# A change to a kernel

A Trainium2 kernel in Tile for eight cores. Each change is traced through the code before it is run; then its result is given, and at the end why.

## The inputs

From the reference program:

~~~python
kernel_name = 'mk_audio_tower_d1_tok_audfeat512_r4_ef332b'
~~~

The reference program's inputs, by name, type and shape, before any split over the cores:

~~~text
x: bfloat16 [8, 375, 23]
L0_tok_W: bfloat16 [128, 115]
L0_tok_b: bfloat16 [128]
L0_attn_ln_g: bfloat16 [128]
L0_attn_ln_b: bfloat16 [128]
L0_attn_w_qkv: bfloat16 [128, 1536]
L0_attn_w_out: bfloat16 [512, 128]
L0_attn_b_out: bfloat16 [128]
L0_attn_w_res: bfloat16 [8, 1, 33, 1]
L0_ffn_positions: bfloat16 [128, 128]
L0_ffn_scales: bfloat16 [128]
L0_ffn_value_weight: bfloat16 [128, 128, 128]
L0_ffn_out_W: bfloat16 [128, 128]
L0_ffn_out_b: bfloat16 [128]
~~~

## The kernel

This version passes the check below. Parts that the changes do not touch are left out, as marked.

~~~python
import ml_dtypes
import numpy as np
import concourse.bass as bass
from concourse import mybir
from concourse.kernels.custom_comms.operand import get_peer_info
from concourse.libnrt import ArmIdentity
F = mybir.dt.float32
B = mybir.dt.bfloat16
H = mybir.dt.float16
ACT = mybir.ActivationFunctionType
ALU = mybir.AluOpType
AX = mybir.AxisListType
PAD = 13
N = 384
NTOK = 2968.0
EPS = 1e-5
HALVES = (slice(0, 64), slice(64, 128))
def input_shard_spec():
    return {"x": (("core_a", "core_b", "hbm"), None, None)}
def kernel(tc, ins, outs):
    nc = tc.nc
    out = outs[0]
    GROUP = [list(range(8))]
    PA = {ArmIdentity(k, n=128).logical: ArmIdentity(k, n=128).pa for k in range(128)}
    v, s, g, pe, sp = nc.vector, nc.scalar, nc.gpsimd, nc.tensor, nc.sync
# ... lines 26 to 41 left out
    sdram = nc.inline_tensor(sn, name="stab")
    def mm(o, l, r, start=True, stop=True, **k):
        return pe.matmul(o, l, r, start=start, stop=stop, **k)
    def quad(o, l, r, pairs, start=True, stop=True):
        for j, p in enumerate(pairs):
            for sl in HALVES:
                mm(o[sl, j, :], l(sl, p), r(sl, p), start=start, stop=stop, skip_group_check=True)
    ENG = mybir.EngineType
    with (
        nc.allow_low_precision(reason="fp32 inside, rounded once on output"),
        tc.manual_schedule(engines={ENG.SP, ENG.PE, ENG.DVE, ENG.Activation, ENG.Pool}),
        tc.sbuf_pool(name="cst", bufs=1) as cp,
        tc.sbuf_pool(name="wk", bufs=3) as wp,
        tc.sbuf_pool(name="pk", bufs=4) as kp,
        tc.sbuf_pool(name="yk", bufs=6) as yp,
        tc.psum_pool(name="psa", bufs=3) as pa,
        tc.psum_pool(name="psb", bufs=3) as pb,
        tc.psum_pool(name="psc", bufs=1) as pc,
        tc.tile_pool(name="dr", bufs=1, space=bass.MemoryType.DRAM) as dp,
    ):
        cnt = [0]
        def T(shape, dt, name):
            return cp.tile(shape, dt, name=name)
        def ps(name, shape=(128, 512), dt=F, tag="w"):
            cnt[0] += 1
            pool = {"w": pa, "y": pb, "z": pc, "j": pc}[tag]
            return pool.tile(list(shape), dt, name=f"{name}_{cnt[0]}", tag=tag)
        s.preload_act_table_set("natural_log_exp_and_others")
        xw = T([128, 3, 115], B, "xw")
        xin = ins["x"]
        sp.dma_start(out=xw[PAD:128, 0, :], in_=bass.AP(xin, 0, [[23, 115], [1, 115]]))
        sp.dma_start(out=xw[:, 1:3, :], in_=bass.AP(xin, 115 * 23, [[23, 128], [128 * 23, 2], [1, 115]]))
        tokW = T([128, 115], B, "tokW")
        s.dma_start(out=tokW[:], in_=ins["L0_tok_W"][:])
        cols = T([128, 3], B, "cols")
        s.dma_start(out=cols[:, 0:1], in_=ins["L0_tok_b"][:].unsqueeze(1))
        wqkv = T([128, 1536], B, "wqkv")
        sp.dma_start(out=wqkv[:], in_=ins["L0_attn_w_qkv"][:])
        pos = T([128, 128], B, "pos")
        sp.dma_start(out=pos[:], in_=ins["L0_ffn_positions"][:])
        oW = T([128, 128], B, "oW")
        sp.dma_start(out=oW[:], in_=ins["L0_ffn_out_W"][:])
        sel2 = T([32, 3], F, "sel2")
        sp.dma_start(out=sel2[:], in_=sdram[:])
        ct = T([128, 258], B, "ct")
        sp.dma_start(out=ct[:], in_=cdram[:])
        colg = T([128, 2], B, "colg")
        sp.dma_start(out=colg[:, 0:1], in_=ins["L0_attn_ln_g"][:].unsqueeze(1))
        sp.dma_start(out=colg[:, 1:2], in_=ins["L0_attn_ln_b"][:].unsqueeze(1))
        wres = T([8, 33], B, "wres")
        sp.dma_start(out=wres[:], in_=ins["L0_attn_w_res"][:].rearrange("h a k b -> h (a k b)"))
# ... lines 93 to 96 left out
        ident = T([128, 128], B, "ident")
# ... lines 98 to 105 left out
        idf = T([128, 128], F, "idf")
# ... lines 107 to 110 left out
        for sl in HALVES:
# ... lines 112 to 120 left out
        epsc = T([128, 3], F, "epsc")
# ... lines 122 to 124 left out
        mone = T([128, 1], F, "mone")
# ... lines 126 to 128 left out
        V = T([128, 8, 16, 128], B, "V")
        gat = T([128, 3, 8, 128], B, "gat")
        blk = T([8, 8, 64], B, "blk")
        g.affine_select(
            blk[:], onesb[0:8, 0:64].unsqueeze(1).to_broadcast([8, 8, 64]), [[-1, 8], [0, 64]], ALU.is_equal, 0.0,
            base=0, channel_multiplier=1,
        )
        sel = T([128, 24, 16, 8], B, "sel")
        selv = sel[:].rearrange("p a i j -> p a (i j)")
        idx = ident[:].rearrange("p (j d) -> p d j", d=16)
        idn = ident[:].rearrange("p (i g) -> p g i", g=8)
        cen = T([128, 128], B, "cen")
        g.tensor_scalar(cen[:], ident[:], -1.0 / 128, None, ALU.add)
        for i in range(13):
            g.tensor_copy(sel[:, 0:16, i, :], idx)
        jk = [None]
        def warm(n):
            for _ in range(n):
                if jk[0] is None:
                    jk[0] = ps("junk", tag="j")
                mm(jk[0][:, 0:128], wsrc[:, 0:128], wsrc[:, 0:128], skip_group_check=True)
        warm(28)
        HF = 192
        pT = ps("pT", (128, 512), B)
        pe.transpose(pT[0:115, 0:128], xw[:, 0, :], ident[:])
        pe.transpose(pT[0:115, 384:512], tokW[:], ident[:])
        for t in (1, 2):
            pe.transpose(pT[0:115, t * 128 : (t + 1) * 128], xw[:, t, :], ident[:])
        wxT = T([115, 512], B, "wxT")
        v.tensor_copy(wxT[:], pT[0:115, :])
# ... lines 159 to 195 left out
        mm(psm[:], arow[:], sel2[:])
        mkq = T([128, 4, 2, 128], B, "mkq")
        mqk = T([128, 4, 2, 128], B, "mqk")
        pwm = []
        for a, b in ((4, 0), (0, 4)):
            for q, sl in enumerate(HALVES):
                pw = ps("pw", (128, 4, 128), tag="y") if len(pwm) < 3 else ps("pw", (128, 4, 128), tag="z")
                for p in range(4):
                    mm(pw[:, p, :], wT[sl, a + p, :], wT[sl, b + p, :])
                pwm.append(pw)
        bn = T([128, 5], F, "bn")
        v.tensor_copy(bn[:, 3:4], psm[:, 0:1])
        v.tensor_scalar(bn[:, 0:1], psm[:, 0:1], psm[:, 1:2], EPS, ALU.mult, ALU.add)
        s.activation(bn[:, 1:2], psm[:, 2:3], ACT.Ln, bias=bn[:, 0:1])
        s.activation(bn[:, 2:3], bn[:, 1:2], ACT.Exp, scale=-0.5)
        for dst, q, pw in ((mkq, 0, pwm[0]), (mkq, 1, pwm[1])):
            s.copy(dst[:, :, q, :], pw[:])
        warm(16)
        hn = T([128, N], H, "hn")
        pht = [ps("pht", (128, 128), H) for t in range(3)]
        for t in range(3):
            v.tensor_scalar(
                hn[:, t * 128 : (t + 1) * 128], hr[:, t * 128 : (t + 1) * 128], bn[:, 3:4], bn[:, 2:3],
                ALU.subtract, ALU.mult,
            )
            pe.transpose(pht[t][:], hn[:, t * 128 : (t + 1) * 128], idh[:])
        wout = T([128, 4, 128], B, "wout")
        g.tensor_copy(wout[0:1, 0, 0:1], arow[0:1, 0:1])
        gf = T([128, 3], F, "gf")
        g.tensor_copy(gf[:, 0:2], colg[:])
# ... lines 226 to 228 left out
        sp.dma_start(out=wout[:], in_=ins["L0_attn_w_out"][:].rearrange("(a p) c -> p a c", p=128))
        wzd = dp.tile([8, 287], B, name="wzd")
        toep = T([128, 8, 160], B, "toep")
        g.tensor_copy(wz[:, 127:160], wres[:, ::-1])
        sp.dma_start(out=wzd[:], in_=wz[:])
        wzt = wzd[:]
        rows = T([128, 3, 128], B, "rows")
        sp.dma_start(out=rows[:, 0, :], in_=ins["L0_attn_b_out"][:].partition_broadcast(128))
        sp.dma_start(out=rows[:, 1, :], in_=ins["L0_ffn_scales"][:].partition_broadcast(128))
        sp.dma_start(out=rows[:, 2, :], in_=ins["L0_ffn_out_b"][:].partition_broadcast(128))
        sp.dma_start(out=toep[:], in_=bass.AP(wzt.tensor, wzt.offset, [[1, 128], [287, 8], [1, 160]]))
# ... lines 240 to 247 left out
        def lns(t):
            v.bn_stats(st6[:, t, :], pht[t][:])
        def lna(t):
            v.bn_aggr(mv[:, t, :], st6[:, t, :])
            s.activation(lw[:, t : t + 1], mv[:, t, 1:2], ACT.Ln, bias=epsc[:, 1:2], scale=1.0 + EPS)
            s.activation(lw[:, 3 + t : 4 + t], lw[:, t : t + 1], ACT.Exp, scale=-0.5)
        def lnx(t):
            v.tensor_scalar(xn[:, t, :], pht[t][:], mv[:, t, 0:1], lw[:, 3 + t : 4 + t], ALU.subtract, ALU.mult)
        lns(0), lna(0), lns(1), lna(1), lnx(0), lns(2), lna(2), lnx(1), lnx(2)
        s.copy(mqk[:, :, 0, :], pwm[2][:])
        s.copy(mqk[:, :, 1, :], pwm[3][:])
        posT = T([128, 128], B, "posT")
        pos0 = T([128, 128], B, "pos0")
        posq = T([128, 128], B, "posq")
        posb = T([128, 128], F, "posb")
        oWT = T([128, 128], B, "oWT")
        pf_ = ps("pT3", (128, 256), B, tag="y")
        pe.transpose(pf_[:, 0:128], pos[:], ident[:])
        pe.transpose(pf_[:, 128:256], oW[:], ident[:])
        warm(20)
        pxl = ps("pxl", (128, 64), tag="z")
        for t in range(3):
            mm(pxl[:], xn[:, t, :], ct[:, t * 64 : (t + 1) * 64], start=t == 0, stop=t == 2)
        xl = T([128, 64], B, "xl")
        v.scalar_tensor_tensor(xl[:], pxl[:], gf[:, 2:3], cntb[:], ALU.mult, ALU.add)
        hs = T([128, 3, 128], F, "hs")
        for t in range(3):
            s.copy(hs[:, t, :], pht[t][:])
        s.activation(lw[:, 6:9], mv[:, :, 1], ACT.Ln, bias=epsc[:, 0:1])
        s.activation(lw[:, 9:12], lw[:, 6:9], ACT.Exp, scale=-0.5)
        s.copy(pos0[:], pf_[:, 0:128])
        s.copy(oWT[:], pf_[:, 128:256])
        hx = T([128, 3, 128], F, "hx")
        def hx_t(t):
            g.tensor_scalar(hx[:, t, :], hs[:, t, :], mv[:, t, 0:1], lw[:, 9 + t : 10 + t], ALU.subtract, ALU.mult)
        hx_t(0)
        pxT = ps("pxT", (128, N), B)
# ... lines 285 to 299 left out
        for q, sl in enumerate(HALVES):
# ... lines 301 to 318 left out
        U = T([128, 4, 128], H, "U")
# ... lines 320 to 323 left out
        a1 = T([128, 4, N], B, "a1")
        resT = T([128, 4, N], B, "resT")
        P_ = {}
        def tl(t):
            return slice(t * 128, (t + 1) * 128)
        def pv_mm(t):
            P_["v", t] = ps("pv", tag="j" if t == 1 else "w")
            mm(P_["v", t][:], xnR[:, tl(t)], wqkv[:, 1024:1536])
        def pv_ev(t):
            s.copy(vt[:, t, :], P_["v", t][:])
        def p3_mm(p):
            P_["3", p] = ps("p3", (128, N))
            mm(P_["3", p][:], hm[:, tl(p)], xnR[:])
        def p3_mx(p):
            v.tensor_reduce(m3[:, p : p + 1], P_["3", p][:], axis=AX.X, op=ALU.max, negate=True)
        def p3_ex(p):
            s.activation(
                e3r[:, p, :], P_["3", p][:], ACT.Exp, bias=m3[:, p : p + 1], accum_out=m3[:, 4 + p : 5 + p]
            )
        def e3_T(t):
            P_["e3", t] = ps("p3t", (128, 512), B)
            for p in range(4):
                pe.transpose(P_["e3", t][:, tl(p)], e3r[:, p, tl(t)], ident[:])
        def e3_ev(t, e):
            (s.copy if e else v.tensor_copy)(e3[:, t, :], P_["e3", t][:])
        def w3_mm(ps_):
            if "w3" not in P_:
                P_["w3"] = ps("pw3", (128, 4, 64))
            for p in ps_:
                for t in range(3):
                    for q, sl in enumerate(HALVES):
                        c0 = p * 128 + q * 64
                        mm(P_["w3"][sl, p, :], vt[:, t, c0 : c0 + 64], e3[:, t, c0 : c0 + 64], start=t == 0,
                           stop=t == 2, skip_group_check=True)
        def u_mm():
            P_["u"] = ps("pu0", (128, 4, 128))
            quad(P_["u"], lambda sl, p: w3[sl, p, :], lambda sl, p: wout[sl, p, :], range(4))
        def u_ev():
            v.tensor_tensor(U[:], P_["u"][:], r3[:].unsqueeze(2).to_broadcast([128, 4, 128]), op=ALU.mult)
        def p1_mm(t):
            P_["1", t] = ps("p1")
            mm(P_["1", t][:], xnT[:, tl(t)], gm[:], stop=False, skip_group_check=True)
        def p1_mx(t):
            v.tensor_reduce(
                m1[:, t, :], P_["1", t][:].rearrange("p (a b) -> p a b", a=8), axis=AX.X, op=ALU.max, negate=True
            )
        def p1_T(ts_):
            jk[0] = None
            P_["m"] = ps("pm", (8, 256), tag="j")
            for k, t in enumerate(ts_):
                mm(P_["m"][:, k * 128 : (k + 1) * 128], m1[:, t, :], ident[:])
        def p1_Te(ts_):
            v.tensor_copy(
                m1T[:, ts_[0] : ts_[-1] + 1, :].rearrange("p a b -> p (a b)"), P_["m"][:, 0 : len(ts_) * 128]
            )
        def p1_sub(t):
            mm(P_["1", t][:], m1T[:, t, :], blk[:].rearrange("p a b -> p (a b)"), start=False, skip_group_check=True)
        def e1_ex(t):
            s.activation(e1[:, t, :], P_["1", t][:], ACT.Exp)
            e1_sum(t)
        def e1_sum(t):
            src_ = e1[:, t, :].rearrange("p (a b) -> p a b", a=8)
            w_ = 32
            while w_:
                g.tensor_tensor(sq1[:, t, :, 0:w_], src_[:, :, 0:w_], src_[:, :, w_ : 2 * w_], op=ALU.add)
                src_ = sq1[:, t]
                w_ //= 2
        def e1_rec(t):
            e1v = e1[:, t, :].rearrange("p (a b) -> p a b", a=8)
            v.reciprocal(sq1[:, t, :, 1:2], sq1[:, t, :, 0:1])
            g.tensor_tensor(e1v, e1v, sq1[:, t, :, 1:2].to_broadcast([128, 8, 64]), op=ALU.mult)
        def a1_T(t):
            P_["a", t] = ps("pa1", (128, 4, 128), B)
            for p in range(4):
                pe.transpose(P_["a", t][:, p, :], e1[:, t, tl(p)], ident[:])
        def a1_ev(t):
            v.tensor_copy(a1[:, :, tl(t)], P_["a", t][:])
        def cv_mm(p):
            pr = P_["c", p] = ps("pr", (128, N), tag="j")
            for t in range(3):
                lo_c = max(0, t * 128 - 16)
                hi_c = min(N, t * 128 + 144)
                q0 = lo_c - (t * 128 - 16)
                for q, sl in enumerate(HALVES):
                    c0 = p * 128 + q * 64
                    mm(pr[sl, lo_c:hi_c], vt[:, t, c0 : c0 + 64], toep[:, 2 * p + q, q0 : q0 + hi_c - lo_c],
                       start=t == 0, stop=t == 2, skip_group_check=True)
        def cv_ev(p):
            s.copy(resT[:, p, :], P_["c", p][:])
        def ro_mm(t):
            P_["o", t] = ps("po", (128, 128))
            mm(P_["o", t][:], idf[:], hx[:, t, :], stop=False)
            for p in range(4):
                mm(P_["o", t][:], resT[:, p, tl(t)], wout[:, p, :], start=False, stop=False)
        def fw_q():
            P_["q"] = ps("pq", (128, 256), tag="j")
            mm(P_["q"][:, 0:128], cen[:], pos0[:])
            mm(P_["q"][:, 128:256], onesb[:], posq[:])
        def fw_qe():
            s.mul(posT[:], P_["q"][:, 0:128], -2.0)
            s.copy(posb[:], P_["q"][:, 128:256])
            g.memset(gat[:], 0.0)
        bg = {
            "0A": lambda: (p3_mm(0), p1_mm(2), p3_mx(0)),
            "0G": lambda: (p3_mm(1), fw_q()),
            "0B": lambda: (p3_ex(0), fw_qe(), p1_mx(2)),
            "1A": lambda: (p1_T((2,)), p1_Te((2,)), p3_mx(1)),
            "1G": lambda: (p3_mm(2), p1_sub(2)),
            "1B": lambda: (e1_ex(2), p3_ex(1), e1_rec(0), p3_mx(2)),
            "2A": lambda: (p3_mm(3),),
            "2G": lambda: (cv_mm(0),),
            "2B": lambda: (p3_ex(2), cv_ev(0), e1_rec(1), p3_mx(3)),
            "3A": lambda: (cv_mm(1),),
            "3G": lambda: (a1_T(0),),
            "3B": lambda: (p3_ex(3), cv_ev(1), a1_ev(0)),
            "4A": lambda: (cv_mm(2), a1_T(1), e1_rec(2), a1_ev(1)),
            "4G": lambda: (e3_T(0), e3_T(1)),
            "4B": lambda: (e3_ev(0, 1), cv_ev(2), e3_ev(1, 0)),
            "5A": lambda: (e3_T(2), cv_mm(3), e3_ev(2, 0)),
            "5G": lambda: (w3_mm(range(4)),),
            "5B": lambda: (s.copy(w3[:], P_["w3"][:]), cv_ev(3), v.reciprocal(r3[:], m3[:, 4:8])),
            "6A": lambda: (a1_T(2), u_mm(), a1_ev(2), u_ev()),
            "6G": lambda: (ro_mm(0), ro_mm(1), ro_mm(2)),
        }
        p1_mm(0)
        p1_mm(1)
        p1_mx(0)
        p1_mx(1)
        pv_mm(0)
        pv_mm(1)
        pv_ev(0)
        pv_ev(1)
        v.reciprocal(sm[:, 8:12], sm[:, 4:8])
        rcol = T([128, 4, 2], H, "rcol")
        v.tensor_tensor(
            rcol[:],
            ct[:, 256:258].unsqueeze(1).to_broadcast([128, 4, 2]),
            sm[:, 8:12].unsqueeze(2).to_broadcast([128, 4, 2]),
            op=ALU.mult,
# ... lines 463 to 475 left out
        paT = ps("paT", (128, 4, 64), H, tag="y")
# ... lines 477 to 479 left out
        g.tensor_tensor(hx[:], hx[:], rows[:, 0:1, :].to_broadcast([128, 3, 128]), op=ALU.add)
        aT = T([128, 4, 64], H, "aT")
        s.copy(aT[:], paT[:])
        p1_T((0, 1))
        pv_mm(2)
        p1_Te((0, 1))
        PR = ((0, 1), (2, 3))
        G16 = T([128, 4, 64], H, "G16")
        pG = []
        for q in range(2):
            pg_ = ps("pG", (128, 2, 64), tag="y")
            quad(pg_, lambda sl, p: aT[sl, p, :], lambda sl, p: aT[sl, p, :], PR[q])
            pG.append(pg_)
        v.tensor_copy(G16[:, 0:2, :], pG[0][:])
        s.copy(G16[:, 2:4, :], pG[1][:])
        p1_sub(0)
        p1_sub(1)
        s.activation(posq[:], pos0[:], ACT.Square)
        pv_ev(2)
        e1_ex(0)
        e1_ex(1)
        pGG = []
        for q in range(2):
            pg_ = ps("pGG", (128, 2, 64), tag="y")
            quad(pg_, lambda sl, p: G16[sl, p, :], lambda sl, p: G16[sl, p, :], PR[q])
            pGG.append(pg_)
        g.tensor_copy(V[0:1, 0:8, 0, 0:1], cmg[0:1, 0:8].unsqueeze(2))
        vsrc = ins["L0_ffn_value_weight"]
        for a in range(8):
            sp.dma_start(
                out=V[:, a].rearrange("p d e -> p (d e)"),
                in_=bass.AP(vsrc, a * 16384, [[131072, 16], [2048, 8], [1, 2048]]),
            )
        pcm = ps("pcm", (128, 16), tag="z")
        mm(pcm[:], onesf[:], cmg[:])
        cv = T([128, 4], F, "cv")
        v.tensor_reduce(cv[:, 0:1], pcm[:], axis=AX.X, op=ALU.max)
        v.reciprocal(cv[:, 1:2], cv[:, 0:1])
        R = []
        gt = T([128, 4, 64], F, "gt")
        v.tensor_scalar(gt[:], G16[:], cv[:, 1:2], -3.5, ALU.mult, ALU.mult)
        v.tensor_tensor(cv[:, 3:4], cv[:, 1:2], cv[:, 1:2], op=ALU.mult)
        Y = []
        for q in range(2):
            y = yp.tile([128, 2, 64], H, name="Y", tag=f"Y{q}")
            s.activation(y[:], G16[:, 2 * q : 2 * q + 2, :], ACT.Copy, scale=cv[:, 1:2])
            Y.append(y)
        for q in range(2):
            r_ = yp.tile([128, 2, 64], H, name="R", tag=f"R{q}")
            v.scalar_tensor_tensor(r_[:], pGG[q][:], cv[:, 3:4], gt[:, 2 * q : 2 * q + 2, :], ALU.mult, ALU.add)
            R.append(r_)
        Z = yp.tile([128, 4, 64], H, name="Z", tag="Z")
        s.activation(Z[:], an[:], ACT.Copy, scale=cv[:, 1:2])
        def zfin(R, S, Z):
            pz = ps("pzz2", (128, 4, 64), tag="z")
            for sl in HALVES:
                mm(pz[sl], i3p[sl, :], Z[sl], start=True, stop=False, skip_group_check=True)
            for sl in HALVES:
                mm(pz[sl], i275[sl, :], S[sl], start=False, stop=False, skip_group_check=True)
            quad(pz, lambda sl, p: R[p // 2][sl, p % 2, :], lambda sl, p: S[sl, p, :], range(4), start=False)
            Zn = yp.tile([128, 4, 64], H, name="Z", tag="Z")
            s.mul(Zn[:], pz[:], 0.25)
            return Zn
        S = Rp = None
        for it in range(6):
            if it:
# ... lines 546 to 550 left out
                for q in range(2):
                    r_ = yp.tile([128, 2, 64], H, name="R", tag=f"R{q}")
                    v.scalar_tensor_tensor(r_[:], Y[q][:], -3.5, pz[q][:], ALU.mult, ALU.add)
                    R.append(r_)
                Z = zfin(Rp, S, Z)
# ... lines 556 to 558 left out
            if it < 5:
# ... lines 560 to 565 left out
                for q in range(2):
# ... lines 567 to 569 left out
                    y = yp.tile([128, 2, 64], H, name="Y", tag=f"Y{q}")
# ... lines 571 to 575 left out
            S = yp.tile([128, 4, 64], H, name="S", tag="S")
            v.scalar_tensor_tensor(S[:], Z[:], 3.5, pzz[:], ALU.mult, ALU.subtract)
            bg[f"{it}B"]()
            Y = Yn
        bg["6A"]()
        Z = zfin(R, S, Z)
        bg["6G"]()
        P = T([128, 4, 128], B, "P")
        for q in range(2):
            pP = ps("pP", (128, 2, 128), tag="y")
            quad(pP, lambda sl, p: Z[sl, p, :], lambda sl, p: U[sl, p, :], PR[q])
            (s.copy if q else v.tensor_copy)(P[:, 2 * q : 2 * q + 2, :], pP[:])
        h2 = T([128, 3, 128], F, "h2")
        h2b = T([128, 3, 128], F, "h2b")
        mv2 = T([128, 3, 2], F, "mv2")
        st2 = T([128, 3, 6], F, "st2")
        f2 = T([128, 3, 8], F, "f2")
        xf = T([128, 3, 128], B, "xf")
        at = T([128, 3, 128], B, "at")
        XR = T([128, 3, 16, 128], B, "XR")
        AR = T([128, 3, 8, 128], B, "AR")
        xd = [dp.tile([128, 128], B, name=f"xd{t}") for t in range(3)]
        ad = [dp.tile([128, 128], B, name=f"ad{t}") for t in range(3)]
        h2h = T([128, 3, 128], B, "h2h")
        def head(t):
            sl = tl(t)
            po = P_["o", t][:]
            for p in range(4):
                mm(po, a1[:, p, sl], P[:, p, :], start=False, stop=p == 3)
            yield
            if t:
                s.copy(h2[:, t, :], po)
                s.copy(h2h[:, t, :], po)
                po = h2[:, t, :]
                yield
            else:
                v.tensor_copy(h2h[:, t, :], po)
            v.bn_stats(st2[:, t, :], po)
            v.bn_aggr(mv2[:, t, :], st2[:, t, :])
            pxf = ps("pxf", (128, 128), B, tag="y")
            pe.transpose(pxf[:], h2h[:, t, :], ident[:])
            g.tensor_scalar(f2[:, t, 7:8], mv2[:, t, 1:2], EPS, None, ALU.add)
            g.tensor_tensor(f2[:, t, 2:3], f2[:, t, 7:8], mone[:], op=ALU.pow)
            g.tensor_scalar(f2[:, t, 3:4], mv2[:, t, 1:2], f2[:, t, 2:3], 128.0, ALU.mult, ALU.mult)
            yield
            hT = wp.tile([128, 128], B, name="hT", tag="hT")
            v.tensor_copy(hT[:], pxf[:])
            pd = ps("pd", (128, 128), tag="z")
            mm(pd[:], hT[:], posT[:])
            s.activation(f2[:, t, 0:1], mv2[:, t, 1:2], ACT.Ln, bias=epsc[:, 0:1])
            s.activation(f2[:, t, 1:2], f2[:, t, 0:1], ACT.Exp, scale=-0.5)
            yield
            d2 = wp.tile([128, 128], F, name="d2", tag="d2")
            v.scalar_tensor_tensor(d2[:], pd[:], f2[:, t, 1:2], posb[:], ALU.mult, ALU.add)
            v.tensor_scalar(d2[:], d2[:], f2[:, t, 3:4], 1e-12, ALU.add, ALU.max)
            v.tensor_scalar(xf[:, t, :], po, mv2[:, t, 0:1], f2[:, t, 1:2], ALU.subtract, ALU.mult)
            if t:
                g.tensor_tensor(h2b[:, t, :], po, rows[:, 2, :], op=ALU.add)
            else:
                v.tensor_tensor(h2b[:, t, :], po, rows[:, 2, :], op=ALU.add)
            yield
            s.activation(d2[:], d2[:], ACT.Ln)
            s.activation(d2[:], d2[:], ACT.Exp, scale=0.5)
            s.activation(d2[:], d2[:], ACT.Ln, bias=epsc[:, 2:3])
            s.activation(d2[:], d2[:], ACT.Exp, scale=-1.0)
            pxr = []
            pxf = ps("pxf", (128, 128), B, tag="y")
            pe.transpose(pxf[:], xf[:, t, :], ident[:])
            xfT = wp.tile([128, 128], B, name="xfT", tag="xfT")
            if t == 0:
                v.tensor_copy(xfT[:], pxf[:])
                for q in range(4):
                    if q < 3:
                        pxr.append(ps("pxr", (128, 4, 128)))
                    else:
                        pxr.append(ps("pxr", (128, 4, 128), tag="y"))
                    for k in range(4):
                        mm(pxr[q][:, k, :], selv[:, q * 4 + k, :], xfT[:])
            yield
            v.tensor_tensor(d2[:], d2[:], rows[:, 1, :], op=ALU.mult)
            v.tensor_reduce(f2[:, t, 4:5], d2[:], axis=AX.X, op=ALU.max, negate=True)
            if t:
                s.copy(xfT[:], pxf[:])
                sp.dma_start(out=xd[t][:], in_=xfT[:])
                xdt = xd[t][:]
                sp.dma_start(
                    out=XR[:, t].rearrange("p d e -> p (d e)"),
                    in_=bass.AP(xdt.tensor, xdt.offset, [[0, 16], [2048, 8], [1, 2048]]),
                )
            else:
                s.copy(XR[:, t, 8:12, :], pxr[2][:])
            yield
            s.activation(at[:, t, :], d2[:], ACT.Exp, bias=f2[:, t, 4:5], accum_out=f2[:, t, 5:6])
            if t == 0:
                v.tensor_copy(XR[:, t, 0:4, :], pxr[0][:])
                v.tensor_copy(XR[:, t, 4:8, :], pxr[1][:])
            yield
            pat = ps("pat", (128, 128), B, tag="z" if t else "w")
            pe.transpose(pat[:], at[:, t, :], ident[:])
            atT = wp.tile([128, 128], B, name="atT", tag="atT")
            (s.copy if t else v.tensor_copy)(atT[:], pat[:])
            if t:
                sp.dma_start(out=ad[t][:], in_=atT[:])
                adt = ad[t][:]
                sp.dma_start(
                    out=AR[:, t].rearrange("p d e -> p (d e)"),
                    in_=bass.AP(adt.tensor, adt.offset, [[1024, 16], [0, 8], [1, 1024]]),
                )
            else:
                par = [ps("par", (128, w_, 128), tag=g_) for w_, g_ in ((1, "y"), (4, "w"), (3, "w"))]
                for k in range(8):
                    q = (k + 3) // 4
                    mm(par[q][:, (k + 3) % 4 if q else 0, :], selv[:, 16 + k, :], atT[:])
                s.copy(XR[:, t, 12:16, :], pxr[3][:])
                v.tensor_copy(AR[:, t, 0:1, :], par[0][:])
                s.copy(AR[:, t, 1:5, :], par[1][:])
                s.copy(AR[:, t, 5:8, :], par[2][:])
            v.reciprocal(f2[:, t, 6:7], f2[:, t, 5:6])
        C0 = (12, 0, 0)
        def prod(t, ng):
            c = C0[t]
            pr_ = kp.tile([128, 16, 128], B, name="prod", tag="prod")
            P_["pr", t, ng] = pr_
            cuts = (0, 5, 13) if t == 0 and ng == 0 else (0, 13)
            for a, b in zip(cuts, cuts[1:]):
                v.tensor_tensor(
                    pr_[:, a:b, c:], XR[:, t, a:b, c:], AR[:, t, ng : ng + 1, c:].to_broadcast([128, b - a, 128 - c]),
                    op=ALU.mult,
                )
            g.tensor_tensor(
                pr_[:, 13:16, c:], XR[:, t, 13:16, c:], AR[:, t, ng : ng + 1, c:].to_broadcast([128, 3, 128 - c]),
                op=ALU.mult,
            )
        def mats(t, ng):
            c = C0[t]
            if ng == 0:
                P_["pf", t] = ps("pf", (128, 128), tag="y")
            for dg in range(16):
                mm(P_["pf", t][:, c:], V[:, ng, dg, :], P_["pr", t, ng][:, dg, c:], start=ng == 0 and dg == 0,
                   stop=ng == 7 and dg == 15)
        def fin1(t):
            c = C0[t]
            fT = P_["fT", t] = wp.tile([128, 128], B, name="fT", tag="fT")
            if c:
                g.memset(fT[:, 0:c], 0.0)
            s.copy(fT[:, c:], P_["pf", t][:, c:])
        def fin2(t):
            py = ps("py", (128, 128), tag="y")
            mm(py[:], P_["fT", t][:], oWT[:])
            v.scalar_tensor_tensor(gat[:, t, 0], py[:], f2[:, t, 6:7], h2b[:, t, :], ALU.mult, ALU.add)
        OUTS = ((0, 115), (115, 243), (243, 371))
        with tc.collective(replica_groups=GROUP, shared_outs=[gat[:]], sems=3) as cc:
            first_send = [True]
            def send(t):
                for arm in tc.SwitchCoreId([mybir.EngineType.Pool], n=128):
                    r = arm.logical % 8
                    root = arm.logical - r
                    if r:
                        info = get_peer_info(arm.pa, PA[root])
                        cc.remote_dma(
                            gat[:, t, r],
                            gat[:, t, 0],
                            remote_sem=cc.sems[t],
                            pid=info.peer_pid,
                            routing_id=info.peer_routing_id,
                            dma_engine_mask=info.peer_dma_mask,
                        )
                    else:
                        if first_send[0]:
                            cc.wait_entry_barrier(synchronizes=[])
                        n_in = sum(
                            bin(get_peer_info(PA[root + q], arm.pa).peer_dma_mask).count("1") for q in range(1, 8)
                        )
                        cc.wait_inc(cc.sems[t], n_in, acquire=[gat[:, t]])
                first_send[0] = False
                a, b = OUTS[t]
                sp.dma_start(
                    out=out[:, a:b, :].rearrange("r t c -> t r c"), in_=gat[PAD if t == 0 else 0 : 128, t]
                )
            hd = [head(t) for t in range(3)]
            def adv(t, n=1):
                for _ in range(n):
                    next(hd[t], None)
            adv(0, 2)
            adv(1)
            adv(2)
            adv(0)
            adv(1)
            adv(2)
            warm(6)
            adv(0)
            adv(0)
            adv(1)
            warm(4)
            adv(0)
            warm(4)
            adv(0)
            warm(8)
            adv(0)
            seq = [(t, ng) for t in range(3) for ng in range(8)]
            AHEAD = 3
            for i in range(len(seq) + AHEAD):
                if i < len(seq):
                    prod(*seq[i])
                if i >= AHEAD:
                    t, ng = seq[i - AHEAD]
                    mats(t, ng)
                    if t and ng == 0:
                        fin1(t - 1)
                    if t and ng == 1:
                        fin2(t - 1)
                        send(t - 1)
                adv(1)
                adv(2)
            fin1(2)
            fin2(2)
            send(2)
~~~

## The check

Each version is built for the chip and then run in the instruction-level simulator with its race detector on. The run must end, and the outputs must be finite and agree with the reference within bounds. A version can fail by a data race, a semaphore race, a deadlock, NaN or inf, wrong values, a read of memory that it has not written, or a refusal by the build. The simulator fills memory that was never written with NaN and refuses most reads of bytes that still belong to an earlier tile. Tile gives a tile its slot at its first write; tiles of one tag take their slots in the order in which the code first writes them, while other ready work may be reordered; a deadlock over slots is found when the kernel is built.

## Change 1, to the kernel above

~~~diff
--- before.py
+++ after.py
@@ -60,10 +60,13 @@
         tc.tile_pool(name="dr", bufs=1, space=bass.MemoryType.DRAM) as dp,
     ):
         cnt = [0]
+        jk = [None]
         def T(shape, dt, name):
             return cp.tile(shape, dt, name=name)
         def ps(name, shape=(128, 512), dt=F, tag="w"):
             cnt[0] += 1
+            if tag == "j":
+                jk[0] = None
             pool = {"w": pa, "y": pb, "z": pc, "j": pc}[tag]
             return pool.tile(list(shape), dt, name=f"{name}_{cnt[0]}", tag=tag)
         s.preload_act_table_set("natural_log_exp_and_others")
@@ -141,7 +144,6 @@
         g.tensor_scalar(cen[:], ident[:], -1.0 / 128, None, ALU.add)
         for i in range(13):
             g.tensor_copy(sel[:, 0:16, i, :], idx)
-        jk = [None]
         def warm(n):
             for _ in range(n):
                 if jk[0] is None:
@@ -208,7 +210,7 @@
         v.tensor_scalar(bn[:, 0:1], psm[:, 0:1], psm[:, 1:2], EPS, ALU.mult, ALU.add)
         s.activation(bn[:, 1:2], psm[:, 2:3], ACT.Ln, bias=bn[:, 0:1])
         s.activation(bn[:, 2:3], bn[:, 1:2], ACT.Exp, scale=-0.5)
-        for dst, q, pw in ((mkq, 0, pwm[0]), (mkq, 1, pwm[1])):
+        for dst, q, pw in ((mkq, 0, pwm[0]), (mkq, 1, pwm[1]), (mqk, 1, pwm[3])):
             s.copy(dst[:, :, q, :], pw[:])
         warm(16)
         hn = T([128, N], H, "hn")
@@ -255,7 +257,6 @@
             v.tensor_scalar(xn[:, t, :], pht[t][:], mv[:, t, 0:1], lw[:, 3 + t : 4 + t], ALU.subtract, ALU.mult)
         lns(0), lna(0), lns(1), lna(1), lnx(0), lns(2), lna(2), lnx(1), lnx(2)
         s.copy(mqk[:, :, 0, :], pwm[2][:])
-        s.copy(mqk[:, :, 1, :], pwm[3][:])
         posT = T([128, 128], B, "posT")
         pos0 = T([128, 128], B, "pos0")
         posq = T([128, 128], B, "posq")
@@ -264,7 +265,7 @@
         pf_ = ps("pT3", (128, 256), B, tag="y")
         pe.transpose(pf_[:, 0:128], pos[:], ident[:])
         pe.transpose(pf_[:, 128:256], oW[:], ident[:])
-        warm(20)
+        warm(34)
         pxl = ps("pxl", (128, 64), tag="z")
         for t in range(3):
             mm(pxl[:], xn[:, t, :], ct[:, t * 64 : (t + 1) * 64], start=t == 0, stop=t == 2)
@@ -411,10 +412,19 @@
         def cv_ev(p):
             s.copy(resT[:, p, :], P_["c", p][:])
         def ro_mm(t):
-            P_["o", t] = ps("po", (128, 128))
-            mm(P_["o", t][:], idf[:], hx[:, t, :], stop=False)
-            for p in range(4):
-                mm(P_["o", t][:], resT[:, p, tl(t)], wout[:, p, :], start=False, stop=False)
+            n = 2 if t else 1
+            P_["o", t] = ps("po", (128, n, 128))
+            mm(P_["o", t][:], idf[:], hx[:, t : t + n, :], stop=False, skip_group_check=True)
+            for k in range(n):
+                for p in range(4):
+                    mm(P_["o", t][:, k, :], resT[:, p, tl(t + k)], wout[:, p, :], start=False, stop=False,
+                       skip_group_check=True)
+        def po_mm(t):
+            n = 2 if t else 1
+            for k in range(n):
+                for p in range(4):
+                    mm(P_["o", t][:, k, :], a1[:, p, tl(t + k)], P[:, p, :], start=False, stop=p == 3,
+                       skip_group_check=True)
         def fw_q():
             P_["q"] = ps("pq", (128, 256), tag="j")
             mm(P_["q"][:, 0:128], cen[:], pos0[:])
@@ -424,13 +434,13 @@
             s.copy(posb[:], P_["q"][:, 128:256])
             g.memset(gat[:], 0.0)
         bg = {
-            "0A": lambda: (p3_mm(0), p1_mm(2), p3_mx(0)),
-            "0G": lambda: (p3_mm(1), fw_q()),
-            "0B": lambda: (p3_ex(0), fw_qe(), p1_mx(2)),
-            "1A": lambda: (p1_T((2,)), p1_Te((2,)), p3_mx(1)),
-            "1G": lambda: (p3_mm(2), p1_sub(2)),
+            "0A": lambda: (p3_mm(0), warm(4), p3_mx(0)),
+            "0G": lambda: (p1_mm(2), warm(2)),
+            "0B": lambda: (e1_ex(1), p3_ex(0), p1_mx(2)),
+            "1A": lambda: (p3_mm(1), p1_T((2,)), p1_Te((2,)), p3_mx(1)),
+            "1G": lambda: (p3_mm(2), p1_sub(2), warm(2)),
             "1B": lambda: (e1_ex(2), p3_ex(1), e1_rec(0), p3_mx(2)),
-            "2A": lambda: (p3_mm(3),),
+            "2A": lambda: (p3_mm(3), warm(2), s.activation(posq[:], pos0[:], ACT.Square)),
             "2G": lambda: (cv_mm(0),),
             "2B": lambda: (p3_ex(2), cv_ev(0), e1_rec(1), p3_mx(3)),
             "3A": lambda: (cv_mm(1),),
@@ -443,7 +453,7 @@
             "5G": lambda: (w3_mm(range(4)),),
             "5B": lambda: (s.copy(w3[:], P_["w3"][:]), cv_ev(3), v.reciprocal(r3[:], m3[:, 4:8])),
             "6A": lambda: (a1_T(2), u_mm(), a1_ev(2), u_ev()),
-            "6G": lambda: (ro_mm(0), ro_mm(1), ro_mm(2)),
+            "6G": lambda: (fw_q(), fw_qe(), ro_mm(0)),
         }
         p1_mm(0)
         p1_mm(1)
@@ -492,12 +502,9 @@
             pG.append(pg_)
         v.tensor_copy(G16[:, 0:2, :], pG[0][:])
         s.copy(G16[:, 2:4, :], pG[1][:])
+        pv_ev(2)
+        warm(2)
         p1_sub(0)
-        p1_sub(1)
-        s.activation(posq[:], pos0[:], ACT.Square)
-        pv_ev(2)
-        e1_ex(0)
-        e1_ex(1)
         pGG = []
         for q in range(2):
             pg_ = ps("pGG", (128, 2, 64), tag="y")
@@ -512,6 +519,8 @@
             )
         pcm = ps("pcm", (128, 16), tag="z")
         mm(pcm[:], onesf[:], cmg[:])
+        p1_sub(1)
+        warm(8)
         cv = T([128, 4], F, "cv")
         v.tensor_reduce(cv[:, 0:1], pcm[:], axis=AX.X, op=ALU.max)
         v.reciprocal(cv[:, 1:2], cv[:, 0:1])
@@ -530,6 +539,7 @@
             R.append(r_)
         Z = yp.tile([128, 4, 64], H, name="Z", tag="Z")
         s.activation(Z[:], an[:], ACT.Copy, scale=cv[:, 1:2])
+        e1_ex(0)
         def zfin(R, S, Z):
             pz = ps("pzz2", (128, 4, 64), tag="z")
             for sl in HALVES:
@@ -597,100 +607,155 @@
         xd = [dp.tile([128, 128], B, name=f"xd{t}") for t in range(3)]
         ad = [dp.tile([128, 128], B, name=f"ad{t}") for t in range(3)]
         h2h = T([128, 3, 128], B, "h2h")
-        def head(t):
-            sl = tl(t)
-            po = P_["o", t][:]
-            for p in range(4):
-                mm(po, a1[:, p, sl], P[:, p, :], start=False, stop=p == 3)
-            yield
-            if t:
-                s.copy(h2[:, t, :], po)
-                s.copy(h2h[:, t, :], po)
-                po = h2[:, t, :]
-                yield
-            else:
-                v.tensor_copy(h2h[:, t, :], po)
-            v.bn_stats(st2[:, t, :], po)
-            v.bn_aggr(mv2[:, t, :], st2[:, t, :])
+        def rep_a(t, atT, tags, evs):
+            cuts = (0, 1, 5, 8) if len(tags) == 3 else (0, 4, 8)
+            for q, (a, b) in enumerate(zip(cuts, cuts[1:])):
+                par = ps("par", (128, b - a, 128), tag=tags[q])
+                for k in range(a, b):
+                    mm(par[:, k - a, :], selv[:, 16 + k, :], atT)
+                evs.append((AR[:, t, a:b, :], par))
+        hT = T([128, 3, 128], B, "hT")
+        xfT = T([128, 3, 128], B, "xfT")
+        atT = T([128, 3, 128], B, "atT")
+        dd = T([128, 3, 128], F, "dd")
+        def head0():
+            po_mm(0)
+            ro_mm(1)
+            po = P_["o", 0][:, 0, :]
+            v.tensor_copy(h2h[:, 0, :], po)
+            v.bn_stats(st2[:, 0, :], po)
+            v.bn_aggr(mv2[:, 0, :], st2[:, 0, :])
             pxf = ps("pxf", (128, 128), B, tag="y")
-            pe.transpose(pxf[:], h2h[:, t, :], ident[:])
-            g.tensor_scalar(f2[:, t, 7:8], mv2[:, t, 1:2], EPS, None, ALU.add)
-            g.tensor_tensor(f2[:, t, 2:3], f2[:, t, 7:8], mone[:], op=ALU.pow)
-            g.tensor_scalar(f2[:, t, 3:4], mv2[:, t, 1:2], f2[:, t, 2:3], 128.0, ALU.mult, ALU.mult)
-            yield
-            hT = wp.tile([128, 128], B, name="hT", tag="hT")
-            v.tensor_copy(hT[:], pxf[:])
+            pe.transpose(pxf[:], h2h[:, 0, :], ident[:])
+            po_mm(1)
+            v.tensor_copy(hT[:, 0, :], pxf[:])
             pd = ps("pd", (128, 128), tag="z")
-            mm(pd[:], hT[:], posT[:])
-            s.activation(f2[:, t, 0:1], mv2[:, t, 1:2], ACT.Ln, bias=epsc[:, 0:1])
-            s.activation(f2[:, t, 1:2], f2[:, t, 0:1], ACT.Exp, scale=-0.5)
-            yield
-            d2 = wp.tile([128, 128], F, name="d2", tag="d2")
-            v.scalar_tensor_tensor(d2[:], pd[:], f2[:, t, 1:2], posb[:], ALU.mult, ALU.add)
-            v.tensor_scalar(d2[:], d2[:], f2[:, t, 3:4], 1e-12, ALU.add, ALU.max)
-            v.tensor_scalar(xf[:, t, :], po, mv2[:, t, 0:1], f2[:, t, 1:2], ALU.subtract, ALU.mult)
-            if t:
-                g.tensor_tensor(h2b[:, t, :], po, rows[:, 2, :], op=ALU.add)
-            else:
-                v.tensor_tensor(h2b[:, t, :], po, rows[:, 2, :], op=ALU.add)
-            yield
-            s.activation(d2[:], d2[:], ACT.Ln)
-            s.activation(d2[:], d2[:], ACT.Exp, scale=0.5)
-            s.activation(d2[:], d2[:], ACT.Ln, bias=epsc[:, 2:3])
-            s.activation(d2[:], d2[:], ACT.Exp, scale=-1.0)
+            mm(pd[:], hT[:, 0, :], posT[:])
+            s.activation(f2[:, 0, 0:1], mv2[:, 0, 1:2], ACT.Ln, bias=epsc[:, 0:1])
+            s.activation(f2[:, 0, 1:2], f2[:, 0, 0:1], ACT.Exp, scale=-0.5)
+            v.tensor_scalar(f2[:, 0, 7:8], mv2[:, 0, 1:2], EPS, None, ALU.add)
+            v.reciprocal(f2[:, 0, 2:3], f2[:, 0, 7:8])
+            v.tensor_scalar(f2[:, 0, 3:4], f2[:, 0, 2:3], mv2[:, 0, 1:2], 128.0, ALU.mult, ALU.mult)
+            b_h2()
+            warm(8)
+            v.scalar_tensor_tensor(dd[:, 0, :], pd[:], f2[:, 0, 1:2], posb[:], ALU.mult, ALU.add)
+            v.tensor_scalar(dd[:, 0, :], dd[:, 0, :], f2[:, 0, 3:4], 1e-12, ALU.add, ALU.max)
+            v.tensor_scalar(xf[:, 0, :], po, mv2[:, 0, 0:1], f2[:, 0, 1:2], ALU.subtract, ALU.mult)
+            b_T()
+            pxf = ps("pxf", (128, 128), B, tag="y")
+            pe.transpose(pxf[:], xf[:, 0, :], ident[:])
+            s.activation(dd[:, 0, :], dd[:, 0, :], ACT.Ln)
+            s.activation(dd[:, 0, :], dd[:, 0, :], ACT.Exp, scale=0.5)
+            v.tensor_copy(xfT[:, 0, :], pxf[:])
+            v.tensor_tensor(h2b[:, 0, :], po, rows[:, 2, :], op=ALU.add)
+            s.activation(dd[:, 0, :], dd[:, 0, :], ACT.Ln, bias=epsc[:, 2:3])
+            s.activation(dd[:, 0, :], dd[:, 0, :], ACT.Exp, scale=-1.0)
+            b_bn()
             pxr = []
-            pxf = ps("pxf", (128, 128), B, tag="y")
-            pe.transpose(pxf[:], xf[:, t, :], ident[:])
-            xfT = wp.tile([128, 128], B, name="xfT", tag="xfT")
-            if t == 0:
-                v.tensor_copy(xfT[:], pxf[:])
-                for q in range(4):
-                    if q < 3:
-                        pxr.append(ps("pxr", (128, 4, 128)))
-                    else:
-                        pxr.append(ps("pxr", (128, 4, 128), tag="y"))
-                    for k in range(4):
-                        mm(pxr[q][:, k, :], selv[:, q * 4 + k, :], xfT[:])
-            yield
-            v.tensor_tensor(d2[:], d2[:], rows[:, 1, :], op=ALU.mult)
-            v.tensor_reduce(f2[:, t, 4:5], d2[:], axis=AX.X, op=ALU.max, negate=True)
-            if t:
-                s.copy(xfT[:], pxf[:])
-                sp.dma_start(out=xd[t][:], in_=xfT[:])
+            for q in range(4):
+                pxr.append(ps("pxr", (128, 4, 128), tag="y" if q == 3 else "w"))
+                for k in range(4):
+                    mm(pxr[q][:, k, :], selv[:, q * 4 + k, :], xfT[:, 0, :])
+            v.tensor_tensor(dd[:, 0, :], dd[:, 0, :], rows[:, 1, :], op=ALU.mult)
+            v.tensor_reduce(f2[:, 0, 4:5], dd[:, 0, :], axis=AX.X, op=ALU.max, negate=True)
+            b_hT()
+            s.activation(at[:, 0, :], dd[:, 0, :], ACT.Exp, bias=f2[:, 0, 4:5], accum_out=f2[:, 0, 5:6])
+            v.tensor_copy(XR[:, 0, 0:4, :], pxr[0][:])
+            v.tensor_copy(XR[:, 0, 4:8, :], pxr[1][:])
+            s.copy(XR[:, 0, 8:12, :], pxr[2][:])
+            b_pd()
+            warm(1)
+            pat = ps("pat", (128, 128), B)
+            pe.transpose(pat[:], at[:, 0, :], ident[:])
+            v.tensor_copy(atT[:, 0, :], pat[:])
+            s.copy(XR[:, 0, 12:16, :], pxr[3][:])
+            evs = []
+            rep_a(0, atT[:, 0, :], ("y", "w", "w"), evs)
+            v.tensor_copy(evs[0][0], evs[0][1][:])
+            for o_, i_ in evs[1:]:
+                s.copy(o_, i_[:])
+        def b_h2():
+            s.copy(h2[:, 1:3, :], P_["o", 1][:])
+            s.copy(h2h[:, 1:3, :], P_["o", 1][:])
+        def b_T():
+            P_["hT"] = ps("phT", (128, 2, 128), B, tag="y")
+            for k in range(2):
+                pe.transpose(P_["hT"][:, k, :], h2h[:, 1 + k, :], ident[:])
+        def b_bn():
+            for t in (1, 2):
+                v.bn_stats(st2[:, t, :], h2[:, t, :])
+            for t in (1, 2):
+                v.bn_aggr(mv2[:, t, :], st2[:, t, :])
+            g.tensor_scalar(f2[:, 1:3, 7:8], mv2[:, 1:3, 1:2], EPS, None, ALU.add)
+            g.tensor_tensor(f2[:, 1:3, 2:3], f2[:, 1:3, 7:8], mone[:].unsqueeze(1).to_broadcast([128, 2, 1]), op=ALU.pow)
+            g.tensor_tensor(f2[:, 1:3, 3:4], f2[:, 1:3, 2:3], mv2[:, 1:3, 1:2], op=ALU.mult)
+            g.tensor_scalar(f2[:, 1:3, 3:4], f2[:, 1:3, 3:4], 128.0, None, ALU.mult)
+        def b_hT():
+            s.copy(hT[:, 1:3, :], P_["hT"][:])
+            s.activation(f2[:, 1:3, 0:1], mv2[:, 1:3, 1:2], ACT.Ln, bias=epsc[:, 0:1])
+            s.activation(f2[:, 1:3, 1:2], f2[:, 1:3, 0:1], ACT.Exp, scale=-0.5)
+            g.tensor_tensor(f2[:, 1:3, 6:7], f2[:, 1:3, 1:2], mv2[:, 1:3, 0:1], op=ALU.mult)
+            g.tensor_scalar(f2[:, 1:3, 6:7], f2[:, 1:3, 6:7], -1.0, None, ALU.mult)
+            g.tensor_tensor(
+                h2b[:, 1:3, :], h2[:, 1:3, :], rows[:, 2:3, :].to_broadcast([128, 2, 128]), op=ALU.add
+            )
+        def b_pd():
+            P_["pd"] = ps("pd", (128, 2, 128), tag="z")
+            for k in range(2):
+                mm(P_["pd"][:, k, :], hT[:, 1 + k, :], posT[:])
+        def b_xf():
+            for t in (1, 2):
+                s.activation(xf[:, t, :], h2[:, t, :], ACT.Identity, bias=f2[:, t, 6:7], scale=f2[:, t, 1:2])
+        def b_xT():
+            P_["xT"] = ps("pxT", (128, 2, 128), B)
+            for k in range(2):
+                pe.transpose(P_["xT"][:, k, :], xf[:, 1 + k, :], ident[:])
+        def b_xe():
+            s.copy(xfT[:, 1:3, :], P_["xT"][:])
+            for t in (1, 2):
+                sp.dma_start(out=xd[t][:], in_=xfT[:, t, :])
                 xdt = xd[t][:]
                 sp.dma_start(
                     out=XR[:, t].rearrange("p d e -> p (d e)"),
                     in_=bass.AP(xdt.tensor, xdt.offset, [[0, 16], [2048, 8], [1, 2048]]),
                 )
-            else:
-                s.copy(XR[:, t, 8:12, :], pxr[2][:])
-            yield
-            s.activation(at[:, t, :], d2[:], ACT.Exp, bias=f2[:, t, 4:5], accum_out=f2[:, t, 5:6])
-            if t == 0:
-                v.tensor_copy(XR[:, t, 0:4, :], pxr[0][:])
-                v.tensor_copy(XR[:, t, 4:8, :], pxr[1][:])
-            yield
-            pat = ps("pat", (128, 128), B, tag="z" if t else "w")
-            pe.transpose(pat[:], at[:, t, :], ident[:])
-            atT = wp.tile([128, 128], B, name="atT", tag="atT")
-            (s.copy if t else v.tensor_copy)(atT[:], pat[:])
-            if t:
-                sp.dma_start(out=ad[t][:], in_=atT[:])
-                adt = ad[t][:]
-                sp.dma_start(
-                    out=AR[:, t].rearrange("p d e -> p (d e)"),
-                    in_=bass.AP(adt.tensor, adt.offset, [[1024, 16], [0, 8], [1, 1024]]),
+        def b_d2():
+            for t in (1, 2):
+                v.scalar_tensor_tensor(
+                    dd[:, t, :], P_["pd"][:, t - 1, :], f2[:, t, 1:2], posb[:], ALU.mult, ALU.add
                 )
-            else:
-                par = [ps("par", (128, w_, 128), tag=g_) for w_, g_ in ((1, "y"), (4, "w"), (3, "w"))]
-                for k in range(8):
-                    q = (k + 3) // 4
-                    mm(par[q][:, (k + 3) % 4 if q else 0, :], selv[:, 16 + k, :], atT[:])
-                s.copy(XR[:, t, 12:16, :], pxr[3][:])
-                v.tensor_copy(AR[:, t, 0:1, :], par[0][:])
-                s.copy(AR[:, t, 1:5, :], par[1][:])
-                s.copy(AR[:, t, 5:8, :], par[2][:])
-            v.reciprocal(f2[:, t, 6:7], f2[:, t, 5:6])
+            for t in (1, 2):
+                v.tensor_scalar(dd[:, t, :], dd[:, t, :], f2[:, t, 3:4], 1e-12, ALU.add, ALU.max)
+        def b_ln():
+            d_ = dd[:, 1:3, :]
+            s.activation(d_, d_, ACT.Ln)
+            s.activation(d_, d_, ACT.Exp, scale=0.5)
+            s.activation(d_, d_, ACT.Ln, bias=epsc[:, 2:3])
+            s.activation(d_, d_, ACT.Exp, scale=-1.0)
+        def b_mx():
+            d_ = dd[:, 1:3, :]
+            v.tensor_tensor(d_, d_, rows[:, 1:2, :].to_broadcast([128, 2, 128]), op=ALU.mult)
+            v.tensor_reduce(f2[:, 1:3, 4:5], d_, axis=AX.X, op=ALU.max, negate=True)
+            for t in (1, 2):
+                s.activation(at[:, t, :], dd[:, t, :], ACT.Exp, bias=f2[:, t, 4:5], accum_out=f2[:, t, 5:6])
+        def b_aT():
+            P_["aT"] = ps("paT", (128, 2, 128), B, tag="z")
+            for k in range(2):
+                pe.transpose(P_["aT"][:, k, :], at[:, 1 + k, :], ident[:])
+            s.copy(atT[:, 1:3, :], P_["aT"][:])
+            sp.dma_start(out=ad[2][:], in_=atT[:, 2, :])
+            adt = ad[2][:]
+            sp.dma_start(
+                out=AR[:, 2].rearrange("p d e -> p (d e)"),
+                in_=bass.AP(adt.tensor, adt.offset, [[1024, 16], [0, 8], [1, 1024]]),
+            )
+        def b_ar():
+            evs = []
+            rep_a(1, atT[:, 1, :], ("w", "w"), evs)
+            for o_, i_ in evs:
+                s.copy(o_, i_[:])
+        def b_rz():
+            v.reciprocal(f2[:, :, 6:7], f2[:, :, 5:6])
         C0 = (12, 0, 0)
         def prod(t, ng):
             c = C0[t]
@@ -752,41 +817,26 @@
                 sp.dma_start(
                     out=out[:, a:b, :].rearrange("r t c -> t r c"), in_=gat[PAD if t == 0 else 0 : 128, t]
                 )
-            hd = [head(t) for t in range(3)]
-            def adv(t, n=1):
-                for _ in range(n):
-                    next(hd[t], None)
-            adv(0, 2)
-            adv(1)
-            adv(2)
-            adv(0)
-            adv(1)
-            adv(2)
-            warm(6)
-            adv(0)
-            adv(0)
-            adv(1)
-            warm(4)
-            adv(0)
-            warm(4)
-            adv(0)
-            warm(8)
-            adv(0)
+            head0()
+            dv = {1: (b_d2, b_ln), 4: (b_mx,), 6: (b_rz,)}
+            pl = {0: (b_xf, b_xT, b_xe), 5: (b_aT,), 6: (b_ar,)}
             seq = [(t, ng) for t in range(3) for ng in range(8)]
             AHEAD = 3
             for i in range(len(seq) + AHEAD):
                 if i < len(seq):
                     prod(*seq[i])
+                    for f in dv.get(i, ()):
+                        f()
                 if i >= AHEAD:
                     t, ng = seq[i - AHEAD]
                     mats(t, ng)
+                    for f in pl.get(i - AHEAD, ()):
+                        f()
                     if t and ng == 0:
                         fin1(t - 1)
                     if t and ng == 1:
                         fin2(t - 1)
                         send(t - 1)
-                adv(1)
-                adv(2)
             fin1(2)
             fin2(2)
             send(2)
~~~

### Trace

1. Hunks in order:
   - `jk` moves above `ps`, and any "j" allocation now clears it.
   - The `mqk` copy of `pwm[3]` (tag z) moves earlier, and `warm(20)` becomes `warm(34)`.
   - `ro_mm`/`po_mm` put tiles t=1,2 into one PSUM tile (128,2,128), tag w.
   - The `bg` table is reshuffled: `fw_q`/`fw_qe` (posT, posb, the `gat` memset) move to 6G, and `p1_mm(2)`, `p3_mm(1)`, `e1_ex(1)` shift.
   - `pv_ev(2)`, `p1_sub`, `e1_ex(0)` and posq move.
   - The `head` generators become `head0` plus `b_*` functions. hT, xfT, atT and dd move from pool wk to cst.
   - The final loop drops `adv` and calls functions from `dv` and `pl`.

2. `jk`. Tag "j" has one slot. Could an old junk tile be written after a newer "j" tile took the slot? `if tag == "j": jk[0] = None` drops the handle at each such allocation, and `warm` then makes a new tile. Example: junk made in 1G is reused in 2A, and `cv_mm(0)` in 2G clears it, so the junk has no later access. After `fw_q` in 6G, both readers of `pq` stand in `fw_qe`, before `warm(8)` in `head0`. Slot j always drains first in code order.

3. `mqk`. `pwm[3]` is written before the `bn` lines, and the moved copy only releases its z slot sooner. `mqk` is allocated above the copy. Nothing is read earlier than it is written.

4. Tag w, three slots, through the new `bg`.
   - Before the loop: p1_0, p1_1, pv_2. `pv_ev(2)` and `e1_ex(0)` both stand before the loop, which leaves p1_1.
   - 0A and 0G (taking A, G, B as the order of calls; those call lines are left out): p3_0 and p1_2 make three live.
   - 0B: `e1_ex(1)` and `p3_ex(0)` release two.
   - 1A and 1G: p3_1 and p3_2 beside p1_2 make three again.
   - 1B releases p1_2 and p3_1, and 2A takes p3_3.
   - 6A: `u_mm` is evacuated by `u_ev`.
   - 6G: o_0.

   At no first write are more than three needed.

5. posq is written in 2A and read in `fw_q` at 6G. posT and posb come from 6G and are read in `head0`. The `gat` memset in 6G precedes the collective block and `fin2`. These readers all follow their writers.

6. `ro_mm(1)`: out [128,2,128], moving `hx[:, 1:3, :]`, 256 fp32 columns = 1 KiB, within a 2 KiB bank. Could a later matmul clear the partial sum? The Trainium skill's PSUM page says that `first_mm` clears the bits of the whole bank in the written quadrants. Only the `idf` matmul has start on, it covers all 256 columns, and every later one has `start=False`. `po_mm(1)` adds to both halves. The sums are sound.

7. `head0` slots.
   - w: o_0 and o_1, then pxr[0] in the third. pxr[1] and pxr[2] need o_0 and o_1 gone. `b_h2` holds the last reads of o_1, and `v.tensor_tensor(h2b[:, 0, :], po, ...)` the last read of o_0; both stand before. pat and two par tiles follow the copies of pxr[0..2].
   - y: phT stays until `b_hT`; the two pxf tiles are evacuated, so pxr[3] has room.
   - z: the first pd is read into `dd` before `b_pd`.

   No cycle appears.

8. Space: wk loses tags hT, xfT, atT (3 × 256 B each) and d2 (3 × 512 B), 3840 B per partition. cst gains 3 × 768 + 1536 = 3840 B. The sum is unchanged.

9. f2 column 6 serves twice: `b_hT` puts the negated mean times rstd there for t=1,2, `b_xf` reads it at i=3, and `b_rz` overwrites it at i=6. Column 5 for t=1,2 comes from `b_mx` at i=4, before `b_rz`. `fin2(0)` reads column 6 when seq[9] reaches `mats`, at i=12. The reuse is consistent.

10. The final loop by hand, AHEAD = 3, seq[0..7] = (0,0..7), seq[8..15] = (1,0..7), seq[16..23] = (2,0..7). `dv` is keyed by i, `pl` by i − 3.
    - i=0: `prod(0,0)` reads XR[:,0] and AR[:,0], both written in `head0`.
    - i=1: `b_d2`, `b_ln`.
    - i=3: `prod(0,3)`, `mats(0,0)`, then `b_xf`, `b_xT`, `b_xe`; XR[:,1] and XR[:,2] get their DMAs.
    - i=4: `b_mx`.
    - i=6: `b_rz`.
    - i=8: `prod(1,0)` comes first; then `mats(0,5)` and `pl[5]` = `b_aT`.
    - i=9: `prod(1,1)`; then `mats(0,6)` and `pl[6]` = `b_ar`.

11. Who has written AR[:,1] when `prod(1,0)` reads `AR[:, t, ng : ng + 1, c:]` at i=8, that is AR[:,1,0,0:128]? The printed writers of AR are `rep_a(0, ...)` with its copies for t=0, the DMA in `b_aT` to `AR[:, 2]`, and `s.copy(o_, i_[:])` in `b_ar` for t=1. The last is issued at i=9, after both `prod(1,0)` and `prod(1,1)`. Even `atT[:, 1, :]`, its source, is first written at i=8 after `prod(1,0)`. The removed code filled AR[:,1] by a DMA inside `head(1)`, stepped by `adv(1)`; that write is gone.

12. Could scheduling rescue it? Dependencies follow the code's order of accesses: a read that precedes the write becomes a write-after-read edge, so `b_ar` must wait for the two products. That also means the accesses are ordered, so no race arises. AR is a cst tile allocated after the loop over `it`, with no memset printed, and the left-out lines stand before its allocation. The bytes of AR[:,1,0] and AR[:,1,1] are unwritten when VectorE and GpSimd read them.

13. The rest: XR[:,2] (i=3) and AR[:,2] (i=8) precede `prod(2,0)` at i=16. `prod(1,2)` at i=10 follows `b_ar`. `paT` takes z after `b_d2` read pd. `pow` on Pool keeps its operation, now over [128,2,1] operands.

14. Ranking: no slot cycle, bank conflict or space fault was found. The certain fault on every schedule is that `prod(1,0)` at i=8 reads AR[:,1,0], which is written only at i=9, with `prod(1,1)` in the same state. The bytes hold the simulator's NaN fill, which would spread through `mats` into `gat` if the read were let through; the read itself comes first. The forecast is a failure by a read of unwritten memory.

Verdict before the run: it reads memory that it has not written, or goes out of bounds (chance of passing: 3 in 100).

### Result

The version read memory that it had not written, or went out of bounds.

~~~text
concourse.bass_interp.WorkerFailure: Worker process crashed during simulation: 1 (exit code 1), 2 (exit code 1), 3 (exit code 1), 4 (exit code 1), 5 (exit code 1), 6 (exit code 1), 7 (exit code 1), 8 (exit code 1)
Worker 1 raised RuntimeError: Attempt to read data for sbuf tensor AR_1160 (id: 137) accessed memory that's uninitialized
(The other workers' errors are in this exception's `raised`, and on stderr.)
~~~

## Trying a fix

Step 11 found this: AR_1160 is the `AR` whose slice for t=1 `prod(1, 0)` reads before `b_ar` fills it. The repair must place `b_aT`, then `b_ar`, between `b_mx` at i=4 and i=8; `pl` keys 3 and 4 give i=6 and i=7.

~~~diff
--- before.py
+++ after.py
@@ -820,5 +820,5 @@
             head0()
             dv = {1: (b_d2, b_ln), 4: (b_mx,), 6: (b_rz,)}
-            pl = {0: (b_xf, b_xT, b_xe), 5: (b_aT,), 6: (b_ar,)}
+            pl = {0: (b_xf, b_xT, b_xe), 3: (b_aT,), 4: (b_ar,)}
             seq = [(t, ng) for t in range(3) for ng in range(8)]
             AHEAD = 3
~~~

At i=6 `b_aT` finds both `at` slices written by `b_mx`, and at i=7 `b_ar` fills all eight slices of `AR[:, 1]` before i=8. Its two w tiles come after `b_xe` has read `pxT`, and the z tile after `b_d2` has read `pd`. No space is added. The remaining risk is a fault in the products of t=1, t=2 or the sends that the early stop hid; none shows in the printed code. Chance of passing: 87 in 100.

The patched version passed the check.

The run confirms that filling `AR[:, 1]` before i=8 removes the fault and that no later fault fails the check; the patched version was not run on a chip. The patch cures it: the bytes are written before their first read. The distances of `b_aT` and `b_ar` from `b_mx` at i=4 shrink from four and five trips to two and three. Key 4 for both functions, at i=7, would also meet the order; no run tried it.

## Why change 1 failed

The deciding rule is write before read: with a lag of three trips in `pl` and none in `prod`, a writer keyed k must have k + 3 below the trip of the first product that needs it, because `prod` is called first within a trip. The check states the rule and the message applies it. Before the change, `head(1)` protected these lines: it filled the slice by a DMA from `ad[1]`, and the `adv` calls stepped it ahead of the products of t=1.

A chip could give wrong values: by the code, the products would use whatever SBUF held, and `mats` would sum them into `pf` (not run).

The trace in hindsight. The forecast was right, and steps 10 to 12, which decided it, hold. One remark, in step 4, is false in part. It takes A, G, B as the order of calls and says that those call lines are left out. That is true only of the A and G calls inside the loop: `bg[f"{it}B"]()`, `bg["6A"]()` and `bg["6G"]()` are printed. The recount of step 8 holds: 3 × 3 × 256 + 3 × 512 = 3840 B leave pool wk, and 3 × 768 + 1536 = 3840 B enter cst. The patched version keeps the `bg` table, the `head0` slots and the combined PSUM tile unchanged, so the check found no fault in those places there, which supports steps 4 to 7.

To carry over. When generators stepped inside a pipelined loop become functions keyed by trip number, compute for each slice the trip of its writer and of its first reader, counting the lag (here i − 3) and the order of calls within one trip.
